# A change to a kernel

A Trainium2 kernel in Tile for eight cores. Each change is traced through the code before it is run; then its result is given, and at the end why.

## The inputs

From the reference program:

~~~python
kernel_name = 'mk_recurrent_d1_jaxref_r8_94d95e'
~~~

The reference program's inputs, by name, type and shape, before any split over the cores:

~~~text
L0_attn_x: bfloat16 [4, 512, 256]
L0_attn_Wq: bfloat16 [256, 2048]
L0_attn_Wk: bfloat16 [256, 512]
L0_attn_Wv: bfloat16 [256, 512]
L0_attn_Wo: bfloat16 [2048, 256]
L0_ffn_gate_w: bfloat16 [16, 256]
L0_ffn_w_gate_up: bfloat16 [16, 256, 352]
L0_ffn_w_down: bfloat16 [16, 176, 256]
L0_ffn_shared_gate_up: bfloat16 [256, 704]
L0_ffn_shared_down: bfloat16 [352, 256]
~~~

## The kernel

This version passes the check below. Parts that the changes do not touch are left out, as marked.

~~~python
import contextlib
import functools
import math
import numpy as np
import concourse.bass as bass
from concourse import mybir
from concourse.libnrt import (
    PhysicalAddress,
    get_dma_mask_from_physical,
    logical_to_physical_core_id,
)
from concourse.masks import make_identity
BF = mybir.dt.bfloat16
HF = mybir.dt.float16
F32 = mybir.dt.float32
AF = mybir.ActivationFunctionType
OP = mybir.AluOpType
AX = mybir.AxisListType
NH = 8
S = 512
NT = 4
D = 256
CAP = 32
FFN_BIAS = 15.0
# ... lines 25 to 36 left out
def rope_tables():
    inv = 1.0 / (10000.0 ** (np.arange(64, dtype=np.float64) / 64.0))
    pos = np.arange(S, dtype=np.float64)
    fr = np.outer(inv, pos)
    fr = np.concatenate([fr, fr], 0)
    sc = (pos + 32.0) / 64.0
    xs = np.where((np.arange(128) % 2 == 0)[:, None], sc[None, :], 1.0 / sc[None, :])
    sgn = np.where(np.arange(128) < 64, -1.0, 1.0)[:, None]
# ... lines 45 to 51 stand in the diff
def route(arm, rank_to, rank_from=None):
    base = arm.logical - arm.logical % 8
    chip = phys_of(arm.node_id_4)[base : base + 8]
# ... lines 55 to 156 stand in the diff
    x, wq, wk, wv, wo = (ins["L0_attn_" + n] for n in ("x", "Wq", "Wk", "Wv", "Wo"))
    gw, wgu, wdn, sgu, sdn = (
        ins["L0_ffn_" + n]
        for n in ("gate_w", "w_gate_up", "w_down", "shared_gate_up", "shared_down")
    )
    out = outs[0]
    V, A, G, T, Y = nc.vector, nc.scalar, nc.gpsimd, nc.tensor, nc.sync
    tab_d = nc.inline_tensor(rope_tables(), name="rope")
    with (
        tc.sbuf_pool(name="const", bufs=1) as cp,
        tc.sbuf_pool(name="work", bufs=3) as wp,
        tc.psum_pool(name="pmm", bufs=2) as pmm,
        tc.psum_pool(name="pss", bufs=4) as pss,
        tc.psum_pool(name="ptr", bufs=2) as ptr,
        tc.sbuf_pool(name="shared", bufs=1) as sh,
        contextlib.ExitStack() as es,
    ):
        yb = sh.tile([128, NT, D], BF, name="yb")
        yo = sh.tile([128, NT, D], BF, name="yo")
        fin = [sh.tile([128, 8, D], BF, name=f"fin{i}") for i in range(NT)]
        tcc = es.enter_context(
            tc.collective(
                replica_groups=[list(range(8))], shared_outs=[yo[:]] + [f[:] for f in fin], sems=5
# ... lines 180 to 182 left out
        ms.enter_context(tc.manual_schedule(engines={ET.PE, ET.Activation, ET.DVE, ET.Pool, ET.SP}))
        def mm(dt=F32, shape=(128, 512)):
            return pmm.tile(list(shape), dt, name="mm", tag="mm")
        def sp_tile(dt=F32, shape=(128, 512)):
            return pss.tile(list(shape), dt, name="sp", tag="sp")
        def tp_tile(dt=BF, shape=(128, 2, 512)):
            return ptr.tile(list(shape), dt, name="tp", tag="tp")
        def sb(shape, dt, name):
            return cp.tile(list(shape), dt, name=name)
        x_sb = sb([128, NT, D], BF, "x_sb")
        Y.dma_start(out=x_sb[:, 0:2], in_=x[0, 0:256].rearrange("(t p) f -> p t f", p=128))
        A.dma_start(out=x_sb[:, 2:4], in_=x[0, 256:512].rearrange("(t p) f -> p t f", p=128))
        gw_sb = sb([16, D], BF, "gw_sb")
        A.dma_start(out=gw_sb[:], in_=gw[:, :])
        wk_sb = sb([128, 2, 256], BF, "wk_sb")
        Y.dma_start(out=wk_sb[:], in_=wk.rearrange("(c p) f -> p c f", p=128))
        wq_sb = [sb([128, 2, 512], BF, f"wq_sb{g}") for g in range(2)]
# ... lines 200 to 210 stand in the diff
        wsrc = sb([128, 512], BF, "wsrc")
        V.memset(wsrc[:], 0.0)
        ones = sb([128, 128], BF, "ones")
        V.memset(ones[:], 1.0)
        warm = sb([128, 1], F32, "warm")
# ... lines 216 to 239 stand in the diff
        idw = sb([16, 24], BF, "idw")
        V.tensor_copy(idw[:, 0:16], idb[0:16, 0:16])
        V.tensor_copy(idw[:, 16:24], idb[0:16, 0:8])
        perm = sb([16, 16], BF, "perm")
        V.tensor_copy(perm[:], idw[:, bass.ds(hv * 8, 16)])
        def warm_pe(n):
            w = sp_tile()
            for _ in range(n):
                T.matmul(w[:], lhsT=wsrc[:, 0:128], rhs=wsrc[:], start=True, stop=True)
        warm_pe(4)
        xT = sb([128, 2, S], BF, "xT")
        st = sb([128, NT, 6], F32, "st")
        mv = sb([128, NT, 2], F32, "mv")
        rstd = sb([128, NT], F32, "rstd")
# ... lines 254 to 256 left out
        xtp = [mm(BF) for _ in range(2)]
        for half in range(2):
            for c in range(2):
                for t in (2 * half, 2 * half + 1):
                    T.transpose(xtp[c][:, t * 128 : (t + 1) * 128], x_sb[:, t, c * 128 : (c + 1) * 128], idb[:])
        for t in range(NT):
            V.bn_stats(st[:, t], x_sb[:, t])
        for t in range(NT):
            V.bn_aggr(mv[:, t], st[:, t])
        for c in range(2):
# ... lines 267 to 272 stand in the diff
        sgu_sb = sb([128, 2, 2, 176], BF, "sgu_sb")
        sgu_v = sgu.rearrange("(c p) (g f) -> p c g f", p=128, g=2)
        for c in range(2):
            G.dma_start(out=sgu_sb[:, c], in_=sgu_v[:, c, :, bass.ds(h2 * 176, 176)])
        gps = mm(F32, (128, 32))
        for c in range(2):
            T.matmul(
# ... lines 280 to 283 left out
        lg = mm(F32, (128, NT + 1, 16))
        for c in range(2):
            T.matmul(lg[:, NT], lhsT=ones[:], rhs=gwT[:, c], start=c == 0, stop=c == 1)
        for t in range(NT):
            for c in range(2):
# ... lines 289 to 308 stand in the diff
        V.tensor_tensor(
            out=ng[:], in0=gsum[:].unsqueeze(1).broadcast_to([128, NT, 16]),
            in1=mv[:, :, 0:1].broadcast_to([128, NT, 16]), op=OP.mult,
        )
        lgs = sb([128, NT, 16], F32, "lgs")
        V.tensor_tensor(out=lgs[:], in0=lg[:, 0:NT], in1=ng[:], op=OP.subtract)
        qr = sb([128, NH, S], HF, "qr")
# ... lines 316 to 324 stand in the diff
        def ev32(n):
            return {"A": 0.06 + n * 0.000833, "V": 0.07 + n / 960.0}
        def ev16(n):
            return {"V": 0.07 + n / 1920.0, "A": 0.06 + n * 0.000833}
        def copy(eng, dst, src):
            if eng == "A":
                A.copy(dst, src)
            else:
                V.tensor_copy(dst, src)
        tiles = {}
        def proj(key, w, cols):
            def f(eng):
                ps = sp_tile()
                tiles[key] = ps
                for c in range(2):
                    T.matmul(ps[:], lhsT=w[:, c, cols : cols + 128], rhs=xnT[:, c], start=c == 0, stop=c == 1)
            return f
        def swap(w, r, hs):
            Y.dma_start(out=w[0:64, hs], in_=r[64:128, hs])
            Y.dma_start(out=w[64:128, hs], in_=r[0:64, hs])
        KE = []
        for h in range(2):
            k = op(f"K{h}", pe(1024), proj(("k", h), wk_sb, h * 128), alloc=["sp"], bias=60)
# ... lines 348 to 359 stand in the diff
        pm1 = sb([128, 32], BF, "pm1")
        ex = sb([128, NT, 16], F32, "ex")
        Pm = sb([128, CAP, 8, NT], BF, "Pm")
# ... lines 363 to 365 left out
        Pc = sb([128, 8, NT, CAP], BF, "Pc")
        def r1(e):
            for t in range(NT):
                V.max(top[:, t], lgs[:, t])
            V.tensor_tensor(
                out=msk[:].rearrange("p e t -> p t e"), in0=lgs[:, :, 0:8],
                in1=top[:, :, 1:2].broadcast_to([128, NT, 8]), op=OP.is_ge,
            )
        def r2(e):
            V.tensor_tensor(
                out=dl[:], in0=lgs[:], in1=top[:, :, 0:1].broadcast_to([128, NT, 16]), op=OP.subtract
            )
            V.tensor_tensor(
                out=dl[:], in0=dl[:], in1=rstd[:].unsqueeze(2).broadcast_to([128, NT, 16]), op=OP.mult
            )
        def fpos(e):
            tiles["pos"] = mm(F32, (128, 64))
            mv2 = msk[:].rearrange("p e t -> p (e t)")
            T.matmul(tiles["pos"][:, 0:32], lhsT=ltri[:], rhs=mv2, start=True, stop=True)
            T.matmul(tiles["pos"][0:1, 32:64], lhsT=ones[:, 0:1], rhs=mv2, start=True, stop=True)
        def fpm1(e):
            V.scalar_tensor_tensor(
                out=pm1[:], in0=tiles["pos"][:, 0:32], scalar=1.0, in1=msk[:].rearrange("p e t -> p (e t)"),
                op0=OP.add, op1=OP.mult,
            )
        def fpm(e):
            V.tensor_tensor(
                out=Pm[:].rearrange("p s e t -> p s (e t)"), in0=iota1[:],
                in1=pm1[:].unsqueeze(1).broadcast_to([128, CAP, 32]), op=OP.is_equal,
            )
        def r3(e):
            V.tensor_reduce(out=sm[:], in_=ex[:], axis=AX.X, op=OP.add)
            V.reciprocal(rs[:], sm[:])
            V.tensor_tensor(
                out=cw[:].rearrange("p e t -> p t e"), in0=ex[:, :, 0:8],
                in1=rs[:].unsqueeze(2).broadcast_to([128, NT, 8]), op=OP.mult,
            )
        def fpc(e):
            G.tensor_tensor(
                out=Pc[:].rearrange("p e t s -> p (e t) s"), in0=Pm[:].rearrange("p s e t -> p (e t) s"),
                in1=cw[:].rearrange("p e t -> p (e t)").unsqueeze(2).broadcast_to([128, 32, CAP]), op=OP.mult,
# ... lines 407 to 409 left out
        def fld(e):
            regs["cnt"] = nc.values_load(
                cnt[:], engines=[ET.PE, ET.Activation, ET.Pool], min_val=0, max_val=128,
                skip_runtime_bounds_check_because="a count of the tokens of one 128-token tile",
            )
        R1 = op("R1", {"V": 0.75}, r1, bias=50)
        R2 = op("R2", {"V": 0.45}, r2, deps=[R1], bias=40)
        POS = op("POS", {"PE": 0.05}, fpos, deps=[R1], alloc=["mm"], bias=50)
        PM1 = op("PM1", {"V": 0.15}, fpm1, deps=[POS], bias=50)
        PM = op("PM", {"V": 0.61}, fpm, deps=[PM1], bias=50)
        CM = op(
            "CM", {"V": 0.13},
            lambda e: V.tensor_reduce(out=cnt[:], in_=tiles["pos"][0:1, 32:64], axis=AX.X, op=OP.max), deps=[PM1, PM],
            free=["mm"], bias=45,
        )
        LD = op("LD", {"PE": 0.4}, fld, deps=[CM], also={"A": 0.4, "G": 0.4}, bias=45)
        EX = op("EX", {"A": 0.15}, lambda e: A.activation(ex[:], dl[:], AF.Exp), deps=[R2], bias=40)
        R3 = op("R3", {"V": 0.7}, r3, deps=[EX], bias=30)
        PC = op("PC", {"G": 2.3}, fpc, deps=[PM, R3])
        QE = []
        for h in range(NH):
            k = op(f"Q{h}", pe(1024), proj(("q", h), wq_sb[h // 4], (h % 4) * 128), alloc=["sp"], bias=25 - h)
            QE.append(
# ... lines 433 to 445 stand in the diff
                ps = sp_tile(F32, (128, 256))
                tiles["v", t] = ps
                for c in range(2):
                    T.matmul(
                        ps[:], lhsT=xnT[:, c, t * 128 : (t + 1) * 128], rhs=wv_sb[:, c], start=c == 0, stop=c == 1
                    )
            def fve(e, t=t):
                if e == "A":
                    A.mul(v_sb[:, t], tiles["v", t][:], 0.5)
                else:
                    V.tensor_scalar(
                        out=v_sb[:, t], in0=tiles["v", t][:], scalar1=0.5, scalar2=None, op0=OP.mult
# ... lines 458 to 481 stand in the diff
        for eh in range(2):
            for c in range(2):
                def fg(e, eh=eh, c=c):
                    gp = mm()
                    tiles["g", eh, c] = gp
                    gv = gp[:].rearrange("p (e t s) -> p e t s", e=4, t=NT)
                    for t in range(NT):
                        T.matmul(
                            gv[:, :, t], lhsT=xn[:, t, c * 128 : (c + 1) * 128], rhs=Pv[:, eh * 4 : eh * 4 + 4, t],
                            start=True, stop=True,
                        )
                k = op(f"GA{eh}{c}", pe(512), fg, deps=[PM], alloc=["mm"], bias=30)
                GE[eh, c] = op(
                    f"GE{eh}{c}", ev32(512),
                    lambda e, eh=eh, c=c: copy(
                        e, XgT[eh][:, c].rearrange("p e s -> p (e s)"), tiles["g", eh, c][:]
                    ),
                    deps=[k], free=["mm"], bias=30,
                )
        PcT = sb([128, 8, 128], BF, "PcT")
        PCTE = []
        for eh in range(2):
            def fp(e, eh=eh):
                tp = tp_tile(BF, (128, 512))
                tiles["pct", eh] = tp
                for a in range(4):
                    T.transpose(
                        tp[:, a * 128 : (a + 1) * 128], Pc[:, eh * 4 + a].rearrange("p t s -> p (t s)"), idb[:]
                    )
            k = op(f"PCT{eh}", pe(512), fp, deps=[PC], alloc=["tp"])
            PCTE.append(
                op(
                    f"PCTE{eh}", ev16(512),
                    lambda e, eh=eh: copy(
                        e, PcT[:, eh * 4 : eh * 4 + 4].rearrange("p e t -> p (e t)"), tiles["pct", eh][:]
                    ),
# ... lines 518 to 523 stand in the diff
        HM, YE, GU, SIL = [], [], [], []
        for e_ in range(8):
            def fgu(e, e_=e_):
                gp = sp_tile()
                tiles["gu", e_] = gp
                for j in range(4):
                    for c in range(2):
                        T.matmul(
                            gp[0:88, j * 128 : (j + 1) * 128],
                            lhsT=gu_sb[e_ // 4][:, e_ % 4, c, j * 88 : j * 88 + 88],
# ... lines 534 to 540 stand in the diff
            SIL.append(
# ... lines 542 to 548 stand in the diff
                op(
                    f"HM{e_}", {"V": 0.34},
                    lambda e, e_=e_: V.tensor_tensor(
                        out=hTs[:, e_], in0=sgs[:, e_], in1=tiles["gu", e_][0:88, 256:512], op=OP.mult
                    ),
                    deps=[SIL[-1]], free=["sp"], bias=FFN_BIAS,
                )
            )
            if e_ % 2:
                def fdn(e, p=e_ // 2):
                    yp = mm()
                    tiles["yp", p] = yp
                    for a in range(2):
                        for j in range(2):
                            T.matmul(
# ... lines 564 to 570 stand in the diff
                        lambda e, p=e_ // 2: copy(
                            e, Ye[:, 2 * p : 2 * p + 2].rearrange("p e f -> p (e f)"), tiles["yp", p][:]
                        ),
                        deps=[k], free=["mm"], bias=FFN_BIAS,
                    )
                )
        hS = sb([88, 2, S], BF, "hS")
        sS = sb([88, 2, S], BF, "sS")
        HSM, SSIL = [], []
        for j in range(2):
            def fsh(e, j=j):
                gs = [sp_tile() for _ in range(2)]
                tiles["sh", j] = gs
                for g in range(2):
                    for c in range(2):
                        T.matmul(
                            gs[g][0:88], lhsT=sgu_sb[:, c, g, j * 88 : j * 88 + 88], rhs=xnT[:, c],
                            start=c == 0, stop=c == 1,
                        )
            k = op(f"SH{j}", pe(2048), fsh, alloc=["sp", "sp"], after=7.0, bias=FFN_BIAS - 2)
# ... lines 591 to 597 stand in the diff
                op(
                    f"HSM{j}", {"V": 0.61},
                    lambda e, j=j: V.tensor_tensor(
                        out=hS[:, j], in0=sS[:, j], in1=tiles["sh", j][1][0:88], op=OP.mult
                    ),
# ... lines 603 to 608 stand in the diff
            for t in range(NT):
                for j in range(2):
                    T.matmul(
# ... lines 612 to 614 left out
            for a in range(8):
                for t in range(NT):
                    T.matmul(
# ... lines 618 to 624 stand in the diff
                free=[] if t < 2 else ["tp"], bias=FFN_BIAS,
            )
            for t in range(NT)
# ... lines 628 to 643 stand in the diff
                        for c in range(2):
                            T.matmul(
                                ps[0:88], lhsT=gu_sb[a // 4][:, a % 4, c, q * 88 : q * 88 + 88], rhs=xnT[:, c],
                                start=c == 0, stop=c == 1,
                            )
                    A.activation(cth[:], pg[0:88], AF.Tanh, scale=0.5)
                    A.copy(cg[:], pg[0:88])
                    A.copy(cu[:], pu[0:88])
                    G.tensor_tensor(out=cg[:], in0=cg[:], in1=cu[:], op=OP.mult)
                    G.tensor_scalar(out=cth[:], in0=cth[:], scalar1=1.0, scalar2=0.5, op0=OP.add, op1=OP.mult)
                    G.tensor_tensor(out=hx2[:, j], in0=cth[:], in1=cg[:], op=OP.mult)
                for t in range(NT):
                    ps = pg if t % 2 else pu
                    for j in range(2):
                        T.matmul(
                            ps[:, 0:256], lhsT=hx2[:, j, t * 128 : (t + 1) * 128], rhs=dn_sb[:, a, j],
# ... lines 660 to 667 stand in the diff
        IF = op(
            "IF", {"PE": 0.5}, fif, deps=YB + [LD, SIL[-1], SSIL[-1]], free=["mm", "mm"],
            also={"A": 0.6, "G": 0.3}, bias=FFN_BIAS,
        )
        def fys(e):
            for arm in tc.SwitchCoreId([ET.Pool]):
                pa, mask = route(arm, arm.logical % 8 ^ 1)
                tcc.remote_dma(
                    yo[:], yb[:], remote_sem=tcc.sems[4], pid=pa.pnc, routing_id=pa.rid, dma_engine_mask=mask
                )
            tcc.wait_inc(tcc.sems[4], 16, acquire=[yo[:]])
        YS = op("YS", {"G": 0.3}, fys, deps=[IF], lat=3.5)
        g = sb([128, NT, D], BF, "g")
        y = sb([128, NT, D], BF, "y")
        th = sb([128, NT, D], BF, "th")
        z = sb([128, NT, D], BF, "z")
        fo = [sb([128, 4, D], BF, f"fo{i}") for i in range(NT)]
        HX = op(
            "HX", {"G": 2.75},
            lambda e: G.tensor_scalar(out=hx[:], in0=x_sb[:], scalar1=0.5, scalar2=None, op0=OP.mult), deps=[PC],
            bias=-100,
        )
        GM = {}
        for t in range(NT - 1, -1, -1):
            a_ = op(
                f"YA{t}", {"G": 0.62, "V": 0.21},
                lambda e, t=t: (V if e == "V" else G).tensor_tensor(
                    out=y[:, t], in0=yb[:, t], in1=yo[:, t], op=OP.add
                ),
                deps=[YS], bias=10,
            )
            b_ = op(
# ... lines 700 to 713 stand in the diff
        NPOOL = {3: 2, 2: 2, 1: 1, 0: 1}
        wops = {}
        prevPV, prevW = [], []
        FIN, SDS, COL = [], [], []
        for b, (i, kv) in enumerate(order):
            n, hpb = 128 * (i + 1), HPB[i]
# ... lines 720 to 737 stand in the diff
                        sp[:, o + n - 128 : o + n], lhsT=idb[:], rhs=cmask[:], start=False, stop=True,
                        skip_group_check=True,
                    )
            E = []
            for p in range(4 // hpb):
                early = [GU[7]] if (b == 0 and p < 2) else [SSIL[1], SSIL[0]]
                s_ = op(
                    f"S{b}.{p}", pe(hpb * (n + 128)), functools.partial(fs, p=p),
                    deps=[KR[kv]] + [QR[kv * 4 + p * hpb + a] for a in range(hpb)] + early, alloc=["sp"],
                )
                m_ = op(
                    f"M{b}.{p}", {"V": 0.07 + hpb * n / 960.0},
                    lambda e, p=p, d=d, n=n, hpb=hpb: V.tensor_reduce(
                        out=d["m"][:, p * hpb : p * hpb + hpb],
                        in_=d[p][:, 0 : hpb * n].rearrange("p (a n) -> p a n", a=hpb),
                        axis=AX.X, op=OP.max, negate=True,
                    ),
                    deps=[s_],
                )
                for a in range(hpb):
                    E.append(
                        op(
                            f"E{b}.{p}.{a}", {"A": 0.24 + n * 0.000833},
                            lambda e, p=p, a=a, d=d, n=n, hpb=hpb: A.activation(
                                d["P"][:, p * hpb + a, 0:n], d[p][:, a * n : a * n + n], AF.Exp,
# ... lines 763 to 770 stand in the diff
                rc = op(
                    f"RC{b}.{q}", {"V": 0.08},
                    lambda e, q=q, d=d: V.reciprocal(d["r"][:, 2 * q : 2 * q + 2], d["l"][:, 2 * q : 2 * q + 2]),
                    deps=E[2 * q : 2 * q + 2],
                )
# ... lines 776 to 786 stand in the diff
            PVs = []
            for jp in range((i + 2) // 2):
                j0, nj = 2 * jp, min(2, i + 1 - 2 * jp)
                def ft(e, d=d, j0=j0, nj=nj, jp=jp):
                    tp = tp_tile()
                    d["tp", jp] = tp
                    for c in range(4):
                        for jj in range(nj):
                            T.transpose(
                                tp[:, jj, c * 128 : (c + 1) * 128],
                                d["P"][:, c, (j0 + jj) * 128 : (j0 + jj + 1) * 128], idb[:],
                            )
                def fpv(e, d=d, j0=j0, nj=nj, i=i, kv=kv):
                    if j0 == 0:
                        d["pv"] = mm()
                    for j in range(j0, j0 + nj):
                        T.matmul(
                            d["pv"][:], lhsT=v_sb[:, j, kv * 128 : (kv + 1) * 128], rhs=d["PT"][:, j],
                            start=j == 0, stop=j == i,
                        )
                t_ = op(f"T{b}.{jp}", pe(4 * nj * 128), ft, deps=N, alloc=["tp"])
                te = op(
                    f"TE{b}.{jp}", ev16(nj * 512),
                    lambda e, d=d, j0=j0, nj=nj, jp=jp: copy(e, d["PT"][:, j0 : j0 + nj], d["tp", jp][:, 0:nj]),
                    deps=[t_], free=["tp"],
                )
                PVs.append(
                    op(
                        f"PV{b}.{jp}", pe(nj * 512), fpv, deps=[te] + VE + PVs[-1:] + prevPV,
                        alloc=["mm"] if jp == 0 else [],
# ... lines 817 to 819 left out
            at_ = op(
                f"AT{b}", ev32(512), lambda e, d=d: copy(e, d["at"][:], d["pv"][:]), deps=PVs[-1:], free=["mm"]
            )
            def fw(e, d=d, i=i, kv=kv):
                if kv == 0:
                    wops[i] = mm(F32, (128, 256))
# ... lines 826 to 842 left out
                lambda e, i=i, zt=zt: (V if e == "V" else G).tensor_tensor(
                    out=z[:, i], in0=zt[:], in1=hx[:, i], op=OP.add
                ),
# ... lines 846 to 875 left out
~~~

## The check

Each version is built for the chip and then run in the instruction-level simulator with its race detector on. The run must end, and the outputs must be finite and agree with the reference within bounds. A version can fail by a data race, a semaphore race, a deadlock, NaN or inf, wrong values, a read of memory that it has not written, or a refusal by the build. The simulator fills memory that was never written with NaN and refuses most reads of bytes that still belong to an earlier tile. Tile gives a tile its slot at its first write; tiles of one tag take their slots in the order in which the code first writes them, while other ready work may be reordered; a deadlock over slots is found when the kernel is built. The race detector takes semaphore waits and drains, with what follows from them, as order. Queue order serves between TensorE's matmuls and transposes, except in the row-tile case below; on another engine it does not order a compute instruction's write after an earlier compute instruction's read, whatever the distance. It also counts as data races, when nothing orders them, two engines on one PSUM bank and 32-partition quadrant, reads included; two matmuls from different row tiles of one tiling mode into one bank and quadrant; and two Pool instructions in which different Q7 cores both read or both write the same 16 partitions, the cores being counted from each operand's start partition. A wait on an engine's compute instruction covers its earlier compute instructions. Most reads of SBUF or PSUM bytes last written under another tensor's name are refused, padding included.

## Change 1, to the kernel above

~~~diff
--- before.py
+++ after.py
@@ -45,7 +45,7 @@
     ks = 1.0 / math.sqrt(128.0)
     cq, sq = np.cos(fr) * xs, np.sin(fr) * xs * sgn
     ck, sk = np.cos(fr) / xs * ks, np.sin(fr) / xs * sgn * ks
-    return np.stack([cq, sq, ck, sk], 1).astype(np.float32)
+    return np.stack([cq, sq, ck, sk], 1).astype(np.float16)
 @functools.cache
 def phys_of(node):
     return [logical_to_physical_core_id(lg, node, trn_type="TRN2") for lg in range(128)]
@@ -55,102 +55,47 @@
     ps = chip[arm.logical % 8 if rank_from is None else rank_from]
     pd = chip[rank_to]
     return PhysicalAddress.from_phys(pd), get_dma_mask_from_physical(ps, pd)
+ORDER = """
+V3:P Q5:P VE3:A R1:V Q7:P LGU:S QE5:V Q6:P QE7:A POS:P Q1:P R2:V RQC5:G QE6:A PM1:V K1:P EX:A PM:V QE1:A V0:P
+RQC7:G SWQ3:S KE1:A Q2:P RQC6:V CM:V VE0:A R3:V GA01:P TB1:A RQC1:G GA00:P LDN:S Q0:P QE2:V Q4:P RKC1:G QE0:V
+GE01:A K0:P RQC0:V QE4:A V2:P RQC2:G GA11:P RQS6:V KE0:A SWQ2:S Q3:P VE2:V GE11:A RKC0:V V1:P PC:G SH0:P RQA6:V
+QE3:A SWK:S RQC4:V VE1:A RQC3:V GE00:A RQS7:V SH1:P SSIL0:A SWQ1:S RQA7:V HSM0:V GA10:P HX:G SSIL1:A PCT0:P
+RQS5:V LSD:S GU0:P GE10:A HSM1:V SWQ0:S GU3:P PCTE0:A RQA5:V GU7:P SIL0:A RKS1:V SIL3:A HM0:V WO:S GU5:P SIL7:A
+RQS2:V GU6:P HM7:V RQS4:G SIL5:A HM3:V PCT1:P SIL6:A HM5:V GU4:P RQA2:G PCTE1:V GU2:P RQS1:V SIL4:A RQA4:V GU1:P
+SIL2:A RQS0:G HM4:V LD:P HM2:V DN2:P SIL1:A HM6:V TB2:A HM1:V DN3:P RQA1:G RKA1:V YE2:V S3.2:P S3.0:P RQA0:G
+M3.2:V S3.1:P YE3:A DN0:P M3.0:V E3.2.0:A S3.3:P M3.1:V RQS3:G DN1:P E3.0.0:A M3.3:V S1.3:P E3.1.0:A YE0:V
+RKS0:G S1.2:P E3.3.0:A S1.1:P RC3.0:V M1.2:V YE1:A RQA3:G S1.0:P M1.1:V E1.2.0:A SC:P M1.3:V E1.1.0:A M1.0:V
+E1.3.0:A RC3.1:V RKA0:V N3.3:G E1.0.0:A N3.1:V RC1.1:V N3.0:V N1.2:V S0.0:P YB2:V YB1:A S0.2:P YB3:A M0.0:V
+N3.2:G S0.3:P S0.1:P M0.2:V E0.0.0:A M0.1:V N1.3:G T3.1:P E0.2.0:A T3.0:P M0.3:V E0.1.0:A S2.3:P S2.0:P TE3.0:V
+E0.3.0:A S2.2:P RC0.0:V M2.3:V N0.1:G TE3.1:A S5.0:P RC0.1:V N0.0:V N0.2:V E2.3.0:A M2.0:V M5.0:V S6.0:P
+E2.0.0:A N0.3:G YB0:V E5.0.1:A S2.1:P M6.0:V IF:P M2.1:V S4.1:P E6.0.2:A T0.0:P M2.2:V YS:G E6.0.3:A E2.1.0:A
+RC1.0:V T0.1:P M4.1:V S5.1:P N1.1:A RC2.0:V TE0.0:V N2.1:G S7.0:P E2.2.0:A N1.0:V PV0.0:P N2.0:V TE0.1:V
+E6.0.1:A T1.0:P E6.0.0:A RC2.1:V M5.1:V E4.1.0:A N2.2:G T1.1:P E5.0.0:A N2.3:V PV0.1:P TE1.0:V E5.1.0:A S4.0:P
+YA2:G E5.1.1:A TE1.1:V PV1.0:P AT0:A YA3:G RC5.1:V M4.0:V PV1.1:P TH2:A N5.2:G E4.1.1:A T2.0:P RC6.0:V RC5.0:V
+M7.0:V AT1:A T2.1:P TE2.0:V W0:P N6.0:G TH3:A E7.0.0:A W1:P GM3:V N5.0:G E4.0.1:A N6.1:V TE2.1:V PV2.0:P
+E4.0.0:A Z13:V N5.3:G PV2.1:P E7.0.1:A RC4.1:V RC4.0:V PV3.0:P N5.1:V N4.3:V N4.2:A AT2:V PV3.1:P Z23:G N4.1:A
+T5.0:P RC7.0:V N4.0:V AT3:A N7.1:V N7.0:G RC6.1:V GM2:V T4.0:P E7.0.3:A N6.2:V SD3:G TE5.0:A W2:P N6.3:G TE4.0:V
+W3:P YA0:G E7.0.2:A PV4.0:P YA1:G Z12:V TH0:A T6.0:P RC7.1:V Z22:V AT4:A N7.2:G PV5.0:P N7.3:V GM0:V TH1:A
+TE6.0:V W4:P SD2:G CO3:G AT5:A GM1:V T7.0:P W5:P TE7.0:V PV6.0:P Z11:V AT6:A PV7.0:P Z21:V SD1:G W6:P AT7:A
+CO2:G W7:P Z10:V Z20:V SD0:G CO1:V CO0:V
+"""
 class Sched:
-    W = {"PE": 1.0, "V": 2.0, "A": 1.2, "G": 1.0, "SP": 1.0}
-    LAT = {"PE": 0.2, "V": 0.13, "A": 0.1, "G": 0.1, "SP": 0.0}
-    def __init__(self, slots):
-        self.ops, self.slots = [], dict(slots)
-    def op(self, name, alts, fn, deps=(), alloc=(), free=(), after=0.0, lat=None, bias=0.0, also=None):
-        o = dict(
-            name=name, alts=alts, fn=fn, deps=[d for d in deps], alloc=list(alloc), free=list(free), after=after,
-            lat=lat, bias=bias, also=also or {}, idx=len(self.ops),
-        )
-        self.ops.append(o)
-        return o
+    ENGINE = {"P": "PE", "V": "V", "A": "A", "G": "G", "S": "SP"}
+    def __init__(self):
+        self.ops = {}
+    def op(self, name, alts, fn, deps=()):
+        assert name not in self.ops
+        self.ops[name] = (alts, fn, [d for d in deps])
+        return name
     def run(self):
-        succ = {o["idx"]: [] for o in self.ops}
-        for o in self.ops:
-            for d in o["deps"]:
-                succ[d["idx"]].append(o)
-        for o in reversed(self.ops):
-            o["bl"] = min(o["alts"].values()) + max(
-                [s["bl"] + (o["lat"] if o["lat"] is not None else 0.1) for s in succ[o["idx"]]], default=0.0
-            )
-        free_at = {e: 0.0 for e in self.LAT}
-        avail = dict(self.slots)
-        releases = []
-        pending = list(self.ops)
-        done = []
-        t = 0.0
-        while pending:
-            for r in [r for r in releases if r[0] <= t + 1e-9]:
-                avail[r[1]] += 1
-                releases.remove(r)
-            progress = False
-            for e in self.LAT:
-                if free_at[e] > t + 1e-9:
-                    continue
-                best = None
-                for o in pending:
-                    if e not in o["alts"]:
-                        continue
-                    r = o["after"]
-                    ok = True
-                    for d in o["deps"]:
-                        if "end" not in d:
-                            ok = False
-                            break
-                        if d["lat"] is not None:
-                            lat = d["lat"]
-                        else:
-                            lat = self.LAT[d["eng"]]
-                            if d["eng"] == "PE" and e == "PE":
-                                lat = 0.0
-                        r = max(r, d["end"] + lat)
-                    if not ok or r > t + 1e-9:
-                        continue
-                    need = {}
-                    for a in o["alloc"]:
-                        need[a] = need.get(a, 0) + 1
-                    if any(avail[a] < n for a, n in need.items()):
-                        continue
-                    if any(
-                        max(free_at[e2], t) + du * self.W[e2] < t + o["alts"][e] * self.W[e] - 1e-9
-                        for e2, du in o["alts"].items()
-                        if e2 != e
-                    ):
-                        continue
-                    key = o["bl"] + o["bias"]
-                    if best is None or key > best[0]:
-                        best = (key, o)
-                if best is None:
-                    continue
-                o = best[1]
-                pending.remove(o)
-                o["eng"], o["start"], o["end"] = e, t, t + o["alts"][e]
-                free_at[e] = o["end"]
-                for e2, du in o["also"].items():
-                    free_at[e2] = max(free_at[e2], t) + du
-                for a in o["alloc"]:
-                    avail[a] -= 1
-                for f in o["free"]:
-                    releases.append((o["end"] + 0.1, f))
-                done.append(o)
-                progress = True
-            if not progress:
-                nxt = [x for x in free_at.values() if x > t + 1e-9] + [r[0] for r in releases]
-                nxt += [o["after"] for o in pending if o["after"] > t + 1e-9]
-                nxt += [
-                    d["end"] + (d["lat"] if d["lat"] is not None else x)
-                    for d in done for x in (0.0, self.LAT[d["eng"]])
-                    if d["end"] + (d["lat"] if d["lat"] is not None else x) > t + 1e-9
-                ]
-                assert nxt, [o["name"] for o in pending]
-                t = min(nxt)
-        done.sort(key=lambda o: (o["start"], o["idx"]))
-        for o in done:
-            o["fn"](o["eng"])
-        return done
+        done = set()
+        for tok in ORDER.split():
+            name, e = tok.split(":")
+            alts, fn, deps = self.ops[name]
+            assert self.ENGINE[e] in alts and done.issuperset(deps), name
+            fn(self.ENGINE[e])
+            done.add(name)
+        assert len(done) == len(self.ops)
 def kernel(tc, ins, outs):
     nc = tc.nc
     ET = mybir.EngineType
@@ -200,11 +145,13 @@
         wqv = wq.rearrange("(c p) f -> p c f", p=128)
         Y.dma_start(out=wq_sb[0][:], in_=wqv[:, :, 0:512])
         tab = sb([128, 4, 512], HF, "tab")
+        A.dma_start(out=tab[:, 2:4], in_=tab_d[:, 2:4])
         gu_sb = [sb([128, 4, 2, 352], BF, f"gu_sb{g}") for g in range(2)]
         dn_sb = sb([88, 9, 2, D], BF, "dn_sb")
         Y.dma_start(out=wq_sb[1][:], in_=wqv[:, :, 512:1024])
         wv_sb = sb([128, 2, 256], BF, "wv_sb")
         Y.dma_start(out=wv_sb[:], in_=wv.rearrange("(c p) f -> p c f", p=128))
+        Y.dma_start(out=tab[:, 0:2], in_=tab_d[:, 0:2])
         Y.dma_start(out=gu_sb[0][:], in_=wgu[0:4].rearrange("e (c p) f -> p e c f", p=128))
         wo_sb = sb([128, NH, D], BF, "wo_sb")
         hv = V.partition_id() % 2
@@ -216,24 +163,11 @@
         A.activation(warm[:], ones[:, 0:1], AF.Exp)
         idb = sb([128, 128], BF, "idb")
         make_identity(nc, idb[:])
-        G.dma_start(out=tab[:, 2:4], in_=tab_d[:, 2:4])
-        G.dma_start(out=tab[:, 0:2], in_=tab_d[:, 0:2])
-        cmask = sb([128, 128], BF, "cmask")
-        G.memset(cmask[:], 0.0)
-        G.affine_select(
-            out=cmask[:], in_=cmask[:], compare_op=OP.is_ge, fill=-1.0e30,
-            base=0, pattern=[[-1, 128]], channel_multiplier=1,
-        )
         ltri = sb([128, 128], BF, "ltri")
         G.memset(ltri[:], 1.0)
         G.affine_select(
             out=ltri[:], in_=ltri[:], compare_op=OP.is_gt, fill=0.0,
             base=0, pattern=[[1, 128]], channel_multiplier=-1,
-        )
-        iota1 = sb([128, CAP, 32], BF, "iota1")
-        G.iota(
-            iota1[:], pattern=[[1, CAP], [0, 32]], base=1, channel_multiplier=0,
-            allow_small_or_imprecise_dtypes=True,
         )
         idh = sb([128, 128], HF, "idh")
         V.tensor_copy(idh[:], idb[:])
@@ -267,6 +201,17 @@
             A.copy(xT[:, c], xtp[c][:])
         V.tensor_scalar(out=ve[:], in0=mv[:, :, 1], scalar1=1e-5, scalar2=None, op0=OP.add)
         G.tensor_tensor(out=rstd[:], in0=ve[:], in1=pw[:], op=OP.pow)
+        iota1 = sb([128, CAP, 32], BF, "iota1")
+        G.iota(
+            iota1[:], pattern=[[1, CAP], [0, 32]], base=1, channel_multiplier=0,
+            allow_small_or_imprecise_dtypes=True,
+        )
+        cmask = sb([128, 128], BF, "cmask")
+        G.memset(cmask[:], 0.0)
+        G.affine_select(
+            out=cmask[:], in_=cmask[:], compare_op=OP.is_ge, fill=-1.0e30,
+            base=0, pattern=[[-1, 128]], channel_multiplier=1,
+        )
         hx = sb([128, NT, D], BF, "hx")
         pid = G.partition_id()
         h2 = pid % 2
@@ -289,20 +234,34 @@
                 T.matmul(
                     lg[:, t], lhsT=xT[:, c, t * 128 : (t + 1) * 128], rhs=gwT[:, c], start=c == 0, stop=c == 1
                 )
-        warm_pe(5)
+        warm_pe(2)
         xn = sb([128, NT, D], HF, "xn")
+        nmr = sb([128, 1], F32, "nmr")
+        V.scalar_tensor_tensor(
+            out=nmr[:], in0=mv[:, 3, 0:1], scalar=-1.0, in1=rstd[:, 3:4], op0=OP.mult, op1=OP.mult
+        )
         for t in range(NT):
-            V.tensor_scalar(
-                out=xn[:, t], in0=x_sb[:, t], scalar1=mv[:, t, 0:1], scalar2=rstd[:, t : t + 1],
-                op0=OP.subtract, op1=OP.mult,
-            )
+            if t == 3:
+                A.activation(xn[:, t], x_sb[:, t], AF.Identity, scale=rstd[:, t : t + 1], bias=nmr[:])
+            else:
+                V.tensor_scalar(
+                    out=xn[:, t], in0=x_sb[:, t], scalar1=mv[:, t, 0:1], scalar2=rstd[:, t : t + 1],
+                    op0=OP.subtract, op1=OP.mult,
+                )
         xnT = sb([128, 2, S], HF, "xnT")
-        xnp = [sp_tile(HF) for _ in range(2)]
-        for c in range(2):
-            for t in range(NT):
-                T.transpose(xnp[c][:, t * 128 : (t + 1) * 128], xn[:, t, c * 128 : (c + 1) * 128], idh[:])
-        A.copy(xnT[:, 0], xnp[0][:])
-        V.tensor_copy(xnT[:, 1], xnp[1][:])
+        for hf in range(2):
+            xnp = sp_tile(HF, (128, 2, 256))
+            for t in range(2):
+                for c in range(2):
+                    T.transpose(
+                        xnp[:, c, t * 128 : (t + 1) * 128], xn[:, hf * 2 + t, c * 128 : (c + 1) * 128], idh[:]
+                    )
+            if hf == 1:
+                warm_pe(2)
+            if hf == 0:
+                A.copy(xnT[:, :, 0:256], xnp[:])
+            else:
+                V.tensor_copy(xnT[:, :, 256:512], xnp[:])
         gsum = sb([128, 16], F32, "gsum")
         V.tensor_copy(gsum[:], lg[:, NT])
         ng = sb([128, NT, 16], F32, "ng")
@@ -316,9 +275,12 @@
         qw = sb([128, NH, S], HF, "qw")
         kr = sb([128, 2, S], HF, "kr")
         kw = sb([128, 2, S], HF, "kw")
+        qc = sb([128, NH, S], HF, "qc")
+        kc = sb([128, 2, S], HF, "kc")
         v_sb = sb([128, NT, 256], BF, "v_sb")
-        sc = Sched({"sp": 4, "mm": 2, "tp": 2})
-        op = sc.op
+        sc = Sched()
+        def op(name, alts, fn, deps=(), **model):
+            return sc.op(name, alts, fn, deps)
         C = 0.000517
         def pe(cols):
             return {"PE": cols * C}
@@ -348,12 +310,19 @@
             KE.append(
                 op(f"KE{h}", ev32(512), lambda e, h=h: copy(e, kr[:, h], tiles["k", h][:]), deps=[k], free=["sp"], bias=60)
             )
-        SWK = op("SWK", {"SP": 1.1}, lambda e: swap(kw, kr, slice(0, 2)), deps=KE, lat=2.6, bias=100)
-        def late_weights(e):
+        SWK = op("SWK", {"SP": 1.1}, lambda e: swap(kw, kr, slice(0, 2)), deps=KE, lat=2.0, bias=100)
+        def ld_dn(e):
             Y.dma_start(out=dn_sb[:, 0:8], in_=wdn.rearrange("e (c p) f -> p e c f", p=88))
+        def ld_gu(e):
             Y.dma_start(out=gu_sb[1][:], in_=wgu[4:8].rearrange("e (c p) f -> p e c f", p=128))
+        def ld_sdn(e):
             Y.dma_start(out=dn_sb[:, 8], in_=sdn.rearrange("(c p) f -> p c f", p=88))
-        LW = op("LW", {"SP": 1.7}, late_weights, deps=[KE[0]], lat=5.0, bias=50)
+        def ld_wo(e):
+            Y.dma_start(out=wo_sb[:], in_=wo.rearrange("(h p) f -> p h f", p=128))
+        LDN = op("LDN", {"SP": 2.2}, ld_dn, lat=2.0)
+        LGU = op("LGU", {"SP": 2.2}, ld_gu, lat=2.0)
+        LSD = op("LSD", {"SP": 0.6}, ld_sdn, lat=2.0)
+        WO = op("WO", {"SP": 1.6}, ld_wo, lat=2.0, bias=-10)
         top = sb([128, NT, 8], F32, "top")
         msk = sb([128, 8, NT], BF, "msk")
         dl = sb([128, NT, 16], F32, "dl")
@@ -433,13 +402,12 @@
                 op(f"QE{h}", ev32(512), lambda e, h=h: copy(e, qr[:, h], tiles["q", h][:]), deps=[k], free=["sp"], bias=25 - h)
             )
         SWQ = [
-            op("SWQ0", {"SP": 1.1}, lambda e: swap(qw, qr, slice(0, 4)), deps=QE[0:4], lat=3.2, bias=60),
+            op(
+                f"SWQ{p}", {"SP": 1.1}, lambda e, p=p: swap(qw, qr, slice(2 * p, 2 * p + 2)), deps=QE[2 * p : 2 * p + 2],
+                lat=2.0, bias=40,
+            )
+            for p in range(4)
         ]
-        WO = op(
-            "WO", {"SP": 0.6}, lambda e: Y.dma_start(out=wo_sb[:], in_=wo.rearrange("(h p) f -> p h f", p=128)),
-            after=6.0, lat=5.0, bias=-100,
-        )
-        SWQ.append(op("SWQ1", {"SP": 1.1}, lambda e: swap(qw, qr, slice(4, 8)), deps=QE[4:8], lat=3.2, bias=60))
         VE = []
         for t in range(NT):
             def fv(e, t=t):
@@ -458,24 +426,24 @@
                     )
             k = op(f"V{t}", pe(512), fv, alloc=["sp"])
             VE.append(op(f"VE{t}", ev32(256), fve, deps=[k], free=["sp"]))
-        def rmul(r, ci, h):
+        def rmul(o, r, ci, h):
             def f(e):
-                (V if e == "V" else G).tensor_tensor(out=r[:, h], in0=r[:, h], in1=tab[:, ci], op=OP.mult)
+                (V if e == "V" else G).tensor_tensor(out=o[:, h], in0=r[:, h], in1=tab[:, ci], op=OP.mult)
             return f
         def radd(r, w, h):
             def f(e):
                 (V if e == "V" else G).tensor_tensor(out=r[:, h], in0=r[:, h], in1=w[:, h], op=OP.add)
             return f
-        RV, RVG = {"V": 0.34}, {"V": 0.34, "G": 0.98}
+        RV = {"V": 0.34, "G": 0.98}
         KR, QR = [], []
         for h in range(2):
-            c = op(f"RKC{h}", RV, rmul(kr, 2, h), deps=[KE[h], SWK])
-            s_ = op(f"RKS{h}", RVG, rmul(kw, 3, h), deps=[SWK])
-            KR.append(op(f"RKA{h}", RV, radd(kr, kw, h), deps=[c, s_]))
+            c = op(f"RKC{h}", RV, rmul(kc, kr, 2, h), deps=[KE[h]])
+            s_ = op(f"RKS{h}", RV, rmul(kw, kw, 3, h), deps=[SWK])
+            KR.append(op(f"RKA{h}", RV, radd(kc, kw, h), deps=[c, s_]))
         for h in range(NH):
-            c = op(f"RQC{h}", RVG, rmul(qr, 0, h), deps=[QE[h], SWQ[h // 4]])
-            s_ = op(f"RQS{h}", RVG, rmul(qw, 1, h), deps=[SWQ[h // 4]])
-            QR.append(op(f"RQA{h}", RV, radd(qr, qw, h), deps=[c, s_]))
+            c = op(f"RQC{h}", RV, rmul(qc, qr, 0, h), deps=[QE[h]])
+            s_ = op(f"RQS{h}", RV, rmul(qw, qw, 1, h), deps=[SWQ[h // 2]])
+            QR.append(op(f"RQA{h}", RV, radd(qc, qw, h), deps=[c, s_]))
         XgT = [sb([128, 2, 4, 128], BF, f"XgT{g}") for g in range(2)]
         Pv = Pm[:].rearrange("p s e t -> p e t s")
         GE = {}
@@ -518,6 +486,7 @@
                     deps=[k], free=["tp"],
                 )
             )
+        TB1 = op("TB1", {"A": 1.38}, lambda e: A.activation(warm[:], ones[:, 0:1], AF.Silu), deps=[EX])
         Ye = sb([128, 8, D], BF, "Ye")
         sgs = sb([88, 8, 256], BF, "sgs")
         hTs = sb([88, 8, 256], BF, "hTs")
@@ -534,7 +503,7 @@
                             rhs=XgT[e_ // 4][:, c, e_ % 4], start=c == 0, stop=c == 1,
                         )
             k = op(
-                f"GU{e_}", pe(1024), fgu, deps=[GE[e_ // 4, 0], GE[e_ // 4, 1]] + ([LW] if e_ >= 4 else []),
+                f"GU{e_}", pe(1024), fgu, deps=[GE[e_ // 4, 0], GE[e_ // 4, 1]] + ([LGU] if e_ >= 4 else []),
                 alloc=["sp"], bias=FFN_BIAS,
             )
             GU.append(k)
@@ -542,7 +511,7 @@
                 op(
                     f"SIL{e_}", {"A": 0.275},
                     lambda e, e_=e_: A.activation(sgs[:, e_], tiles["gu", e_][0:88, 0:256], AF.Silu),
-                    deps=[k, EX], bias=FFN_BIAS,
+                    deps=[k, TB1], bias=FFN_BIAS,
                 )
             )
             HM.append(
@@ -564,7 +533,7 @@
                                 yp[:, a * 256 : a * 256 + 256], lhsT=hTs[:, 2 * p + a, j * 128 : (j + 1) * 128],
                                 rhs=dn_sb[:, 2 * p + a, j], start=j == 0, stop=j == 1,
                             )
-                k = op(f"DN{e_ // 2}", pe(1024), fdn, deps=[HM[-1], HM[-2], LW], alloc=["mm"], bias=FFN_BIAS)
+                k = op(f"DN{e_ // 2}", pe(1024), fdn, deps=[HM[-1], HM[-2], LDN], alloc=["mm"], bias=FFN_BIAS)
                 YE.append(
                     op(
                         f"YE{e_ // 2}", ev32(512),
@@ -591,7 +560,7 @@
             SSIL.append(
                 op(
                     f"SSIL{j}", {"A": 0.48}, lambda e, j=j: A.activation(sS[:, j], tiles["sh", j][0][0:88], AF.Silu),
-                    deps=[k, EX], bias=FFN_BIAS,
+                    deps=[k, TB1], bias=FFN_BIAS,
                 )
             )
             HSM.append(
@@ -603,6 +572,7 @@
                     deps=[SSIL[-1]], free=["sp", "sp"], bias=FFN_BIAS,
                 )
             )
+        TB2 = op("TB2", {"A": 1.38}, lambda e: A.activation(warm[:], ones[:, 0:1], AF.Exp), deps=SIL + SSIL)
         def fsc(e):
             ysc = [mm() for _ in range(2)] + [tp_tile(F32, (128, 256)) for _ in range(2)]
             tiles["ysc"] = ysc
@@ -618,7 +588,7 @@
                         ysc[t][:, 0:256], lhsT=PcT[t * 32 : t * 32 + 32, a], rhs=Ye[t * 32 : t * 32 + 32, a],
                         start=False, stop=a == 7, tile_position=(t * 32, 0), skip_group_check=True,
                     )
-        SC = op("SC", {"PE": 4096 * C + 0.3}, fsc, deps=HSM + YE + PCTE, alloc=["mm", "mm", "tp", "tp"], bias=FFN_BIAS)
+        SC = op("SC", {"PE": 4096 * C + 0.3}, fsc, deps=HSM + YE + PCTE + [LSD], alloc=["mm", "mm", "tp", "tp"], bias=FFN_BIAS)
         YB = [
             op(
                 f"YB{t}", ev32(256), lambda e, t=t: copy(e, yb[:, t], tiles["ysc"][t][:, 0:256]), deps=[SC],
@@ -628,16 +598,14 @@
         ]
         cwo = sb([128, 32], F32, "cwo")
         cg = sb([88, S], F32, "cg")
-        cu = sb([88, S], F32, "cu")
+        cu = sb([88, S], BF, "cu")
         cth = sb([88, S], F32, "cth")
         hx2 = sb([88, 2, S], BF, "hx2")
-        yx = sb([128, NT, D], F32, "yx")
-        yacc = sb([128, NT, D], F32, "yacc")
+        yx = sb([128, NT, D], BF, "yx")
         def overflow(pg, pu):
             G.tensor_scalar(out=cwo[:], in0=pm1[:], scalar1=float(-CAP), scalar2=0.0, op0=OP.add, op1=OP.max)
             G.tensor_scalar(out=cwo[:], in0=cwo[:], scalar1=1.0, scalar2=None, op0=OP.min)
             G.tensor_tensor(out=cwo[:], in0=cwo[:], in1=cw[:].rearrange("p e t -> p (e t)"), op=OP.mult)
-            G.memset(yacc[:], 0.0)
             for a in range(8):
                 for j in range(2):
                     for q, ps in ((j, pg), (j + 2, pu)):
@@ -660,8 +628,7 @@
                             start=j == 0, stop=j == 1,
                         )
                     A.mul(yx[:, t], ps[:, 0:256], cwo[:, a * 4 + t : a * 4 + t + 1])
-                G.tensor_tensor(out=yacc[:], in0=yacc[:], in1=yx[:], op=OP.add)
-            G.tensor_tensor(out=yb[:], in0=yb[:], in1=yacc[:], op=OP.add)
+                G.tensor_tensor(out=yb[:], in0=yb[:], in1=yx[:], op=OP.add)
         def fif(e):
             with tc.If(regs["cnt"] > CAP, preferred_fallthrough_block=False):
                 overflow(*tiles["ysc"][0:2])
@@ -700,14 +667,12 @@
                 f"TH{t}", {"A": 0.31}, lambda e, t=t: A.activation(th[:, t], y[:, t], AF.Tanh, scale=0.5), deps=[a_],
                 bias=10,
             )
-            c_ = op(
-                f"T1{t}", {"V": 0.14},
-                lambda e, t=t: V.tensor_scalar(out=th[:, t], in0=th[:, t], scalar1=1.0, scalar2=None, op0=OP.add),
+            GM[t] = op(
+                f"GM{t}", {"V": 0.34},
+                lambda e, t=t: V.scalar_tensor_tensor(
+                    out=g[:, t], in0=th[:, t], scalar=1.0, in1=y[:, t], op0=OP.add, op1=OP.mult
+                ),
                 deps=[b_], bias=10,
-            )
-            GM[t] = op(
-                f"GM{t}", {"V": 0.2},
-                lambda e, t=t: V.tensor_tensor(out=g[:, t], in0=th[:, t], in1=y[:, t], op=OP.mult), deps=[c_], bias=10,
             )
         order = [(i, kv) for i in range(NT - 1, -1, -1) for kv in range(2)]
         HPB = {3: 1, 2: 1, 1: 2, 0: 4}
@@ -720,18 +685,16 @@
             d = {}
             def fs(e, b=b, i=i, kv=kv, n=n, hpb=hpb, p=0, d=d):
                 if "P" not in d:
-                    d["P"] = wp.tile([128, 4, S], BF, name="P", tag="P", bufs=4)
-                    d["m"] = wp.tile([128, 4], F32, name="negm", tag="negm", bufs=4)
-                    d["l"] = wp.tile([128, 4], F32, name="l", tag="l", bufs=4)
-                    d["r"] = wp.tile([128, 4], F32, name="r", tag="r", bufs=4)
-                    d["PT"] = wp.tile([128, NT, 512], BF, name="PT", tag="PT", bufs=4)
-                    d["at"] = wp.tile([128, 512], BF, name="at", tag="at", bufs=4)
+                    d["P"] = sb([128, 4, n], BF, f"P{b}")
+                    d["m"], d["l"], d["r"] = (sb([128, 4], F32, f"{q}{b}") for q in ("negm", "l", "r"))
+                    d["PT"] = sb([128, i + 1, 512], BF, f"PT{b}")
+                    d["at"] = sb([128, 512], BF, f"at{b}")
                 sp = sp_tile()
                 d[p] = sp
                 for a in range(hpb):
                     hh, o = kv * 4 + p * hpb + a, a * n
                     T.matmul(
-                        sp[:, o : o + n], lhsT=qr[:, hh, i * 128 : (i + 1) * 128], rhs=kr[:, kv, 0:n],
+                        sp[:, o : o + n], lhsT=qc[:, hh, i * 128 : (i + 1) * 128], rhs=kc[:, kv, 0:n],
                         start=True, stop=True,
                     )
                     T.matmul(
@@ -763,8 +726,16 @@
                                 bias=d["m"][:, p * hpb + a : p * hpb + a + 1],
                                 accum_out=d["l"][:, p * hpb + a : p * hpb + a + 1],
                             ),
-                            deps=[m_] + SSIL + SIL, free=["sp"] if a == hpb - 1 else [],
+                            deps=[m_, TB2], free=["sp"] if a == hpb - 1 else [],
                         )
+                    )
+            def fnorm(e, c, d, n):
+                if e == "A":
+                    A.mul(d["P"][:, c, 0:n], d["P"][:, c, 0:n], d["r"][:, c : c + 1])
+                else:
+                    (V if e == "V" else G).tensor_scalar(
+                        out=d["P"][:, c, 0:n], in0=d["P"][:, c, 0:n], scalar1=d["r"][:, c : c + 1],
+                        scalar2=None, op0=OP.mult,
                     )
             N = []
             for q in range(2):
@@ -776,11 +747,8 @@
                 for c in (2 * q, 2 * q + 1):
                     N.append(
                         op(
-                            f"N{b}.{c}", {"G": 0.26 + n * 0.0025, "V": 0.13 + n / 3840.0},
-                            lambda e, c=c, d=d, n=n: (V if e == "V" else G).tensor_scalar(
-                                out=d["P"][:, c, 0:n], in0=d["P"][:, c, 0:n], scalar1=d["r"][:, c : c + 1],
-                                scalar2=None, op0=OP.mult,
-                            ),
+                            f"N{b}.{c}", {"G": 0.26 + n * 0.0025, "V": 0.07 + n / 3840.0, "A": 0.2 + n * 0.000833},
+                            functools.partial(fnorm, c=c, d=d, n=n),
                             deps=[rc],
                         )
                     )
~~~

### Trace

**Step 1. Hunks in order.**
- `rope_tables` returns float16. This touches `tab_d`, which feeds `tab` (HF).
- `ORDER` replaces the greedy `Sched`. It fixes the emission order for tags sp (4 slots), mm (2) and tp (2).
- `tab` loads move from `G` to `A` and `Y`. `cmask` and `iota1` move below `rstd`.
- `xn[:, 3]` is made on ACT with a new `nmr`. `xnp` becomes two (128,2,256) HF tiles split by token half.
- New `qc` and `kc`; rope is no longer in place.
- `late_weights` splits into LDN, LGU and LSD; WO has no start time; the swaps become four pairs.
- TB1 and TB2 write `warm`.
- Overflow: `cu` and `yx` become BF, and `yacc` is gone.
- `GM` fuses two ops. `P`, `PT`, `at` and the statistics become per-block `sb` tiles. `N` may run on ACT.

**Step 2. Table load.** Before, float32 went into an HF tile, a cast, which the Trainium skill's DMA page allows only from GpSimd. Does the move to `A` and `Y` break that rule? The table is now `astype(np.float16)` and `tab` is HF, so source and destination dtypes match and the DMA is plain. The two halves 2:4 and 0:2 cover all four rows. The values were already held in fp16.

**Step 3. LayerNorm.** `nmr` = -mean·rstd for tile 3. ACT computes rstd·x + nmr, equal to (x − mean)·rstd. `rstd[:, 3:4]` and `nmr[:]` are [128,1] F32 SBUF operands, legal as scale and bias. Tiles 0–2 stay on VectorE, so all of `xn` is written.

**Step 4. Transposes.** For hf=0, `xn` tiles 0 and 1 go to `xnp[:, c, 0:256]`; for hf=1, tiles 2 and 3. The copies fill `xnT[:, :, 0:256]` and `[:, :, 256:512]`, so every column is written. A tile is 1024 bytes, inside one bank; runs are even and aligned, and a 2-byte transpose overwrites. The extra `warm_pe(2)` writes its own sp tile, which nothing reads.

**Step 5. Rope.** `qc = qr*tab0`, `qw *= tab1`, `qc += qw`. Does `RQC` without the swap dependency corrupt the swap's source? `rmul(qc, qr, 0, h)` only reads `qr`, so the swap still sees raw `qr`. `swap(..., slice(2*p, 2*p+2))` for p=0..3 covers heads 0..7, and `SWQ[h // 2]` matches. Scores read `qc` and `kc`, whose last writers are RQA and RKA.

**Step 6. Names and dependencies in ORDER.** A missing token or dependency would assert.
- QE5, 7, 6, 1, 2, 0, 4, 3 are all there. SWQ3 follows QE6 and QE7; SWK follows KE1 and KE0.
- S3.2 follows RKA1 and RQA6; S0.0 follows RKA0 and RQA0; S6.0 follows RQA0..3.
- GU7 follows LGU, GE11 and GE10. DN2 follows HM4 and HM5; DN3 follows HM6 and HM7. TB2 follows the eighth silu, SIL1.
- SC follows YE0..3, PCTE0/1, HSM0/1 and LSD.
- RC5.1 follows E5.1.0 and E5.1.1; T4.0 follows N4.3, 4.2, 4.1, 4.0; Z13 follows GM3 and W1.

Engines agree with the printed alternatives (RQA1:G, N1.1:A, AT0:A). The alternatives of W, Z, SD and CO stand in left-out lines. Their names Z10–Z13, Z20–Z23, SD0–3 and CO0–3 look complete, but those lines cannot be read.

**Step 7. sp slots, first and middle trips.** After `V1`, Q3 and V1 are live; SH0 makes four. QE3 and VE1 leave two; SH1 makes four; HSM0 leaves two. GU0 makes two, HSM1 leaves one. GU3 and GU7 make three; HM0 leaves two; GU5 and GU6 make four; HM7, HM3 and HM5 leave GU6; GU4, GU2 and GU1 make four. All have drained by HM1. Block 1 reaches four at S1.0, with S3.x released; S0.x also reaches four.

**Step 8. sp slots, late trips.** After S6.0, S2.0, S2.2, S5.0 and S6.0 are live. E2.0.0 frees S2.0 and S2.1 takes it. Then S4.1 is written while S5.0 is not free: E5.0.1 has been emitted, but E5.0.0, its other reader, comes much later. Is that a deadlock? ACT's next ops are E6.0.2, E6.0.3 and E2.1.0; they need M6.0 and M2.1, which VectorE runs without S4.1. E2.1.0 therefore frees S2.1 and S4.1 proceeds.

S5.1 waits for E2.2.0, behind N1.1 and RC1.0, none of which needs S5.1. S7.0 waits for E6.0.1 and E6.0.0, which do not need it. S4.0 follows E5.0.0. No cycle forms.

**Step 9. mm and tp.** POS is free at CM. GA01 and GA00 make two; GE01 precedes GA11; GE00 precedes GA10. DN0 and DN1 follow YE2 and YE3; SC takes both after YE0 and YE1. IF precedes PV0.0. Then AT0 and AT1 precede W0; PV3.0 follows Z13, whose exact reads are left out, as the release of `wops[3]`. The same pattern holds to W6 and W7. For tp: PCTE0/1 before SC, YB2/YB3 before T3.1, TE3.0/TE3.1 before T0.0, TE0.0 before T1.0, TE0.1 before T1.1. No more than two are live.

**Step 10. Per-block tiles.** P{b} is [128,4,n]; E writes 0:n per row and T reads up to (i+1)·128 = n. PT{b} has i+1 slices and PV reads j ≤ i. T3.1 before T3.0 is harmless, since each has its own slice. Growth is about 12 KiB for these plus 10 KiB for `qc` and `kc`, less 7 KiB from the overflow buffers. The printed tiles stay tens of KiB under 208 KiB.

**Step 11. Overflow and gating.** `yb += yx` over eight experts replaces `yacc`: same sum, bf16 rounding per add. All `yx` tiles are written before each add. `GM` computes (th+1)·y as before. `fnorm` on ACT scales by `r`, a [128,1] operand. TB1 and TB2 write only `warm`, which is never read afterwards.

**Step 12. Weighing.** No printed line leaves a buffer unwritten, a dependency unmet or a slot cycle. The riskiest access is S4.1's write with S5.0 half read; E2.1.0, independent of S4.1, closes it by freeing another slot. The forecast is a pass, with the left-out output lines as the remaining doubt.

Verdict before the run: it passes the check (chance of passing: 85 in 100).

### Result

The version passed the check.

## Why change 1 passed

A near version deadlocked:

~~~text
concourse.bass_interp.DeadlockException: Deadlock detected!
Tile sp_1082 (needed by I-1083, InstMatmult from kernel.py::701) is waiting for a slot of tag 'sp' (without tag= or offset=, a tile's tag is its name) of pool 'pss' (bufs=4); all of that tag's slots are held by sp_758, sp_771, sp_788, sp_801.
Tile P_782 (needed by I-1087, InstActivation from kernel.py::729) is waiting for a slot of tag 'P' (without tag= or offset=, a tile's tag is its name) of pool 'work' (bufs=4); all of that tag's slots are held by P_616, P_700, P_744, P_765.
If the tiles on a line above must be live at the same time, raise bufs= for their tag or give some of them another tag.
[cut]
~~~

From that version to this one:

~~~diff
--- before.py
+++ after.py
@@ -599,14 +599,12 @@
         cwo = sb([128, 32], F32, "cwo")
         cg = sb([88, S], F32, "cg")
-        cu = sb([88, S], F32, "cu")
+        cu = sb([88, S], BF, "cu")
         cth = sb([88, S], F32, "cth")
         hx2 = sb([88, 2, S], BF, "hx2")
-        yx = sb([128, NT, D], F32, "yx")
-        yacc = sb([128, NT, D], F32, "yacc")
+        yx = sb([128, NT, D], BF, "yx")
         def overflow(pg, pu):
             G.tensor_scalar(out=cwo[:], in0=pm1[:], scalar1=float(-CAP), scalar2=0.0, op0=OP.add, op1=OP.max)
             G.tensor_scalar(out=cwo[:], in0=cwo[:], scalar1=1.0, scalar2=None, op0=OP.min)
             G.tensor_tensor(out=cwo[:], in0=cwo[:], in1=cw[:].rearrange("p e t -> p (e t)"), op=OP.mult)
-            G.memset(yacc[:], 0.0)
             for a in range(8):
                 for j in range(2):
@@ -631,6 +629,5 @@
                         )
                     A.mul(yx[:, t], ps[:, 0:256], cwo[:, a * 4 + t : a * 4 + t + 1])
-                G.tensor_tensor(out=yacc[:], in0=yacc[:], in1=yx[:], op=OP.add)
-            G.tensor_tensor(out=yb[:], in0=yb[:], in1=yacc[:], op=OP.add)
+                G.tensor_tensor(out=yb[:], in0=yb[:], in1=yx[:], op=OP.add)
         def fif(e):
             with tc.If(regs["cnt"] > CAP, preferred_fallthrough_block=False):
@@ -689,10 +686,8 @@
             def fs(e, b=b, i=i, kv=kv, n=n, hpb=hpb, p=0, d=d):
                 if "P" not in d:
-                    d["P"] = wp.tile([128, 4, S], BF, name="P", tag="P", bufs=4)
-                    d["m"] = wp.tile([128, 4], F32, name="negm", tag="negm", bufs=4)
-                    d["l"] = wp.tile([128, 4], F32, name="l", tag="l", bufs=4)
-                    d["r"] = wp.tile([128, 4], F32, name="r", tag="r", bufs=4)
-                    d["PT"] = wp.tile([128, NT, 512], BF, name="PT", tag="PT", bufs=4)
-                    d["at"] = wp.tile([128, 512], BF, name="at", tag="at", bufs=4)
+                    d["P"] = sb([128, 4, n], BF, f"P{b}")
+                    d["m"], d["l"], d["r"] = (sb([128, 4], F32, f"{q}{b}") for q in ("negm", "l", "r"))
+                    d["PT"] = sb([128, i + 1, 512], BF, f"PT{b}")
+                    d["at"] = sb([128, 512], BF, f"at{b}")
                 sp = sp_tile()
                 d[p] = sp
~~~

The tightest place is `S4.1`. Its sp tile needs one of four slots, then held by S2.2, S5.0, S6.0 and S2.1. The first to go is S2.1, read by `E2.1.0`, which stands behind `E6.0.2` and `E6.0.3` on ACT. What lets `E6.0.2` run is `d["P"] = sb([128, 4, n], BF, f"P{b}")`: block 6 has its own P and waits for no slot.

The near version used `tag="P", bufs=4`. Its message names the loop. Counting ids along `ORDER`, sp_1082 is S4.1, and I-1087, the instruction after its four matmuls, is `E6.0.2`, waiting for P_782, block 6. P_616, P_700, P_744 and P_765 are blocks 1, 0, 2 and 5; sp_758, sp_771, sp_788 and sp_801 are S2.2, S5.0, S6.0 and S2.1. Block 0's P is last read by `T0.0` and `T0.1`, behind S4.1 on TensorE; blocks 1, 2 and 5 are read later still. S4.1 thus waited for `E2.1.0`, that for `E6.0.2`, and that for `T0.1` behind S4.1.

The check's statement gives the first half of the rule, that a tile takes its slot at its first write; the message bears out the second, that it holds the slot until its readers are done, since every holder it names still has a reader later in `ORDER`. The build stopped, so nothing reached a chip.

The trace in hindsight. The forecast was right. Step 8 decided it: it walked the S4.1 wait and found `E2.1.0` free to run. It did not say that this depends on block 6's own P, which only steps 1 and 10 list.

Step 10 is false in "The printed tiles stay tens of KiB under 208 KiB": the printed SBUF tiles add up to about 203 KiB per partition, so about 5 KiB remain. Its 12, 10 and 7 KiB are right.

Steps 6 and 9 lean on left-out lines for W, Z, SD and CO, and step 9 guesses at `Z13`'s reads. Step 9 is also false in "The same pattern holds to W6 and W7": `W4` and `W6` stand before `AT5` and `AT7` in `ORDER`. If the Z operations release `wops` as step 9 takes it, at most two mm tiles are live there all the same. The pass settles those orders and the space for the build and simulator. Whether the overflow arm was taken is not shown.

To carry over. When a fixed issue order replaces a slot-aware scheduler, follow every rotating tag together: an operation waiting for a slot of one tag can block, on its in-order queue, the reader that frees another tag.
